# A change to a kernel

A Trainium2 kernel in raw Bass. Each change is traced through the code before it is run; then its result is given, and at the end why.

## The inputs

From the reference program:

~~~python
kernel_name = 'mk_conv_attn_hybrid_d2_conv_nchw512_r2_a7524b'
~~~

The reference program's inputs, by name, type and shape:

~~~text
x: float32 [2, 256, 32, 32]
L0_conv_norm_w: float32 [256]
L0_conv_norm_b: float32 [256]
L0_conv_wq: float32 [256, 256]
L0_conv_bq: float32 [256]
L0_conv_wk: float32 [256, 256]
L0_conv_bk: float32 [256]
L0_conv_wv: float32 [256, 256]
L0_conv_bv: float32 [256]
L0_conv_wp: float32 [256, 256]
L0_conv_bp: float32 [256]
L1_attn_Wq: float32 [256, 256]
L1_attn_bq: float32 [256]
L1_attn_Wk: float32 [256, 256]
L1_attn_bk: float32 [256]
L1_attn_Wv: float32 [256, 256]
L1_attn_bv: float32 [256]
L1_attn_Wo: float32 [256, 256]
L1_attn_bo: float32 [256]
L1_ffn_Wg: float32 [256, 8]
L1_ffn_bg: float32 [8]
L1_ffn_W1: float32 [8, 256, 384]
L1_ffn_b1: float32 [8, 384]
L1_ffn_W2: float32 [8, 384, 256]
L1_ffn_b2: float32 [8, 256]
~~~

## The kernel

This version passes the check below. Parts that the changes do not touch are left out, as marked.

~~~python
from contextlib import ExitStack
import numpy as np
import concourse.bass as bass
from concourse import mybir
ALU = mybir.AluOpType
ACT = mybir.ActivationFunctionType
AX_X = mybir.AxisListType.X
F32 = mybir.dt.float32
F16 = mybir.dt.float16
U32 = mybir.dt.uint32
P = 128
B = 2
C = 256
CC = C // P
N = 1024
NT = N // P
# ... lines 17 to 22 stand in the diff
E = 8
H = 384
HC = H // P
T = B * N
TT = T // P
# ... lines 28 to 31 left out
SPEC_SCALE = 1.0 / 32
ODD, EVEN = 4 * HALF, 2 * QUARTER
TAB = ODD + 2 * EVEN
# ... lines 35 to 37 left out
def dft_constants():
    k = np.arange(P)
    def rows(freq, length, last):
# ... lines 41 to 43 left out
        weight = np.full(len(freq), 2.0)
# ... lines 45 to 56 left out
    def inverse(parts):
        return np.stack(parts, 1).reshape(P, -1)
    fwd = np.concatenate([forward(o0 + o1, HALF), forward(e, QUARTER), forward(z, QUARTER)], 1)
    inv = np.concatenate([inverse(io0 + io1), inverse(ie), inverse(iz)], 1)
# ... lines 61 to 74 left out
    const16 = np.concatenate([np.eye(P), p[:, None] < p[None, :], np.ones((P, P)), np.tile(p, (P, 1)), token, token], 1)
# ... lines 76 to 81 left out
def conv_attn_moe_kernel(nc, g, out):
    with ExitStack() as ctx:
        def sb(name, shape, dt=F32):
            return ctx.enter_context(nc.sbuf_tensor(name, shape, dt))
        def sem(name):
            return ctx.enter_context(nc.semaphore(name))
        def view(region, at_kb, dims, dt):
            size = int(np.prod(dims)) * (2 if dt == F32 else 1)
            flat = region[:, int(at_kb * 512):int(at_kb * 512) + size]
            if dt == F32:
                flat = flat.bitcast(F32)
            names = "abc"[:len(dims)]
            return flat.rearrange(f"p ({' '.join(names)}) -> p {' '.join(names)}", **dict(zip(names[1:], dims[1:]))) \
                if len(dims) > 1 else flat
        ps = ctx.enter_context(nc.psum_tensor("ps", [P, 8, 512], F32))
# ... lines 97 to 107 left out
        dc_row = sb("dc_row", [1, P])
        half_neg = sb("half_neg", [P, NT])
        def odd(tab, k):
            return tab[:, 512 * k:512 * (k + 1)]
        def even(tab, which, k):
            o = ODD + which * EVEN + QUARTER * k
            return tab[:, o:o + QUARTER]
        late = sb("late", [P, 12 * 1024], F16)
# ... lines 116 to 121 left out
        A = [view(prep, 2 + i, [CC, C], F16) for i in range(2)]
        UW = [view(prep, 4 + 1.25 * i, [CC, C + 1], F16) for i in range(2)]
        gq = sb("gq", [P, CC])
        bo16 = [sb(f"bo16_{i}", [1, C], F16)[:, :] for i in "hl"]
        ub_all = view(late, 16, [C + 1], F32)
        qkvW = [sb(f"qkvW_{i}", [P, CC, 3 * C], F16) for i in "hl"]
        woW = [sb(f"woW_{i}", [P, CC, C], F16) for i in "hl"]
# ... lines 129 to 131 left out
        qkv_row = sb("qkv_row", [1, 3 * C])
        bg_all = sb("bg_all", [P, E])
        l0 = sb("l0", [P, 24 * 1024], F16)
# ... lines 135 to 140 left out
        inv32 = view(l0, 24, [TAB], F32)
        inv = [sb("inv_hi_sb", [P, TAB], F16), sb("inv_lo_sb", [P, TAB], F16)]
        tiles = sb("tiles", [P, 8 * 1024], F16)
# ... lines 144 to 146 left out
        u = [sb(f"u_{i}", [P, 2, C], F16) for i in "hl"]
        sm = sb("sm", [P, 5, B * NT])
        t1 = sb("t1", [P, B, NT, C])
        tst = sb("tst", [P, NT, 6])
        tmv = sb("tmv", [P, NT, 2])
        trs = sb("trs", [P, 3, NT])
        work = sb("work", [P, 8 * 1024], F16)
# ... lines 154 to 157 left out
        xhat = [view(work, 8 + 4 * i, [CC, N], F16) for i in range(2)]
        fold = [view(l0, 16, [4, C], F32), view(tiles, 0, [4, C], F32)]
        prod = [[view(l0, 16 + 4 * i, [4, C], F32) for i in range(2)], [view(work, 4 * i, [4, C], F32) for i in range(2)]]
        prod_pool = [[view(l0, 4 * i, [4, C], F32) for i in range(2)], [view(work, 8 + 4 * i, [4, C], F32) for i in range(2)]]
        cross_pool = [prod_pool[0], [view(tiles, 4 * i, [4, C], F32) for i in range(2)]]
# ... lines 163 to 184 stand in the diff
        EXTRAS_A = {1: "gn1", 2: "gn1", 3: "attnW0", 4: "attnW1", 5: "attnW2", 6: "G1_0_0", 7: "attnW3", 8: "G1_0_1", 9: "G1_1_1",
                    14: "D0_0", 15: "D0_1"}
        EXTRAS_B = {1: "G0_0_1", 2: "G0_1_1", 6: "G1_1_0", 14: "D0_0", 15: "D0_1"}
        def step_fills(n):
# ... lines 189 to 192 left out
                    ring(extras[n], 1, "V", int(extras[n] != "gn1"))
        for args in [("gn0", 1, "V"), ("wpT", 1, "V"), ("gn0", 1, "V"), ("A", 1, "V", 1), ("small", 1, "V"),
                     ("UW", 1, "V", 1), ("G0_0_0", 1, "V", 1), ("G0_1_0", 1, "V", 1), ("U0", 1, "V")]:
            ring(*args)
# ... lines 197 to 206 stand in the diff
                return RING0[f]
            return RING1[f % 2] if f < PHASE2 else RING2[(f - PHASE2) % 8]
        def bank(f):
            return ps[:, bank_of(f), :]
# ... lines 211 to 214 left out
        filled, v_taken, a_taken, high_made = sem("filled"), sem("v_taken"), sem("a_taken"), sem("high_made")
        sums_full, sums_taken = sem("sums_full"), sem("sums_taken")
        def fills(name):
            return [f for f, (_, _, n) in enumerate(RING) if n == name]
        def wait_taken(eng, f):
            eng.wait_ge(v_taken if RING[f][0] == "V" else a_taken, taken_count(f))
# ... lines 221 to 223 left out
        x_in = [sem(f"x_in{q}") for q in range(B * CC)]
# ... lines 225 to 230 left out
        spec_ready, peak_ready, exp_ready, weight_ready = (sem(n) for n in ("spec_ready", "peak_ready", "exp_ready", "weight_ready"))
        y_ready, y_high, y_low = sem("y_ready"), sem("y_high"), sem("y_low")
        cx_half, cx_high, cx_low0, cx_low1 = sem("cx_half"), sem("cx_high"), sem("cx_low0"), sem("cx_low1")
# ... lines 234 to 240 left out
        ACTV = nc.scalar.activation
        V, PL, PE = nc.vector, nc.gpsimd, nc.tensor
# ... lines 243 to 246 left out
        const16 = late_consts[:, 0:2 * P + TT].bitcast(F16)
        ident16, before, all_ones, iota128 = (const16[:, k * P:(k + 1) * P] for k in range(4))
# ... lines 249 to 367 left out
        def _(pool):
# ... lines 369 to 372 left out
            for n, name in enumerate(["bq", "bk", "bv"]):
                pool.dma_start(qkv_row[:, n * C:(n + 1) * C], g[f"L1_attn_{name}"].rearrange("(a n) -> a n", a=1)).then_inc(late_in, 16)
            pool.wait_ge(consts_made, 2)
            def group_root(b):
                wait_taken(pool, fills(f"gn{b}")[1])
                PL.tensor_tensor(gn[:, 3, b * CC:(b + 1) * CC], gn[:, 5, b * CC:(b + 1) * CC], half_neg[:, 0:CC], ALU.pow).then_inc(root_ready, 1)
            group_root(0)
            pool.wait_ge(h0_high, 1)
            PL.tensor_tensor(h[0][1][:, 0, :], h32[:, 0, :], h[0][0][:, 0, :], ALU.subtract).then_inc(h0_low, 1)
            def rstd(n):
                pool.wait_ge(var_ready, n + 1)
                PL.tensor_tensor(trs[:, 1, :], trs[:, 0, :], half_neg[:, :], ALU.pow).then_inc(rstd_ready, 1)
            for n in range(B * NT):
                if n == 2:
                    group_root(1)
                if n in (4, 5):
                    k = n - 4
                    pool.wait_ge(h1_high, k + 1)
                    PL.tensor_tensor(h[1][1][:, k, :], h32[:, k, :], h[1][0][:, k, :], ALU.subtract).then_inc(h1_low, 1)
# ... lines 392 to 394 left out
                PL.tensor_tensor(Pt[1][:, n % 2, :], prob[:, n % 2, :], Pt[0][:, n % 2, :], ALU.subtract).then_inc(p_low, 1)
                if n == 9:
                    rstd(0)
            def expert_low(n):
                pool.wait_ge(we_high, n + 1)
                o = (n % 2) * 2 * CC * H
                PL.tensor_tensor(experts[:, E - 1 - n // 2, o + CC * H:o + 2 * CC * H], stage[n % 2],
# ... lines 402 to 438 stand in the diff
            pool.wait_ge(row_out, 16 * B)
            pool.wait_ge(idx_ready, 1)
            for i in range(TILES + 8):
# ... lines 442 to 451 left out
            for n, q in enumerate(POOL_PAIRS):
                pool.wait_ge(weighed, n + 1)
                js = slice(2 * q, 2 * q + 2)
                PL.tensor_tensor(ygot[:, 0, js, :], ygot[:, 0, js, :], ygot[:, 1, js, :], ALU.add).then_inc(pool_added, 1)
                pool.wait_ge(pool_added, n + 1)
                PL.tensor_tensor(tt[:, js, :], tt[:, js, :], ygot[:, 0, js, :], ALU.add).then_inc(pool_combined, 1)
        @block.scalar
        def _(act):
# ... lines 460 to 465 left out
            def make_high(f, dst, src, **kw):
                act.wait_ge(filled, f + 1)
                ACTV(dst, src, ACT.Identity, **kw).then_inc(high_made, 1)
            def take(f, dst, src, **kw):
                act.wait_ge(filled, f + 1)
                ACTV(dst, src, ACT.Identity, **kw).then_inc(a_taken, 1)
# ... lines 472 to 475 left out
            def normalise(b):
# ... lines 477 to 479 left out
                for k in range(CC):
                    q = b * CC + k
                    ACTV(h32[:, k, :], x_sb[b][:, k, :], ACT.Identity, bias=gn[:, 7, q:q + 1],
                         scale=gn[:, 6, q:q + 1]).then_inc(h32_ready, 1)
            def z_high(b, m, half):
                wait_taken(act, FIRST["small"])
# ... lines 486 to 491 left out
            def with_bias(b, k):
                act.wait_ge(h32_ready, b * CC + k + 1)
                ACTV(x_sb[b][:, k, :], x_sb[b][:, k, :], ACT.Identity, bias=cols[:, BP, k:k + 1]).then_inc(x_biased, 1)
            def take_tokens(b):
                act.wait_ge(sums_full, NT * (b + 1))
                for j in range(0, NT, 2):
                    ACTV(t1[:, b, j:j + 2, :], psV[:, j:j + 2, :], ACT.Identity).then_inc(sums_taken, 1)
            def token_norm():
                act.wait_ge(xshift_ready, 1)
                act.wait_ge(sums_taken, NT // 2)
                for j in range(NT):
                    last = ACTV(xn[:, j, :], t1[:, 0, j, :], ACT.Identity, bias=trs[:, 2, j:j + 1], scale=trs[:, 1, j:j + 1])
                last.then_inc(xn_ready, 1)
            def xf_hi_part(b, i):
# ... lines 506 to 540 stand in the diff
                    wait_taken(act, fills("gate0")[1])
                o = (n % 2) * 2 * CC * H
                ACTV(experts[:, E - 1 - n // 2, o:o + CC * H], stage[n % 2], ACT.Identity).then_inc(we_high, 1)
            def normal_rows(b):
                act.wait_ge(shift_ready, b + 1)
                for j in range(NT):
                    last = ACTV(rows[b][:, j, :], t1[:, b, j, :], ACT.Identity, bias=trs[:, 2, j:j + 1], scale=trs[:, 1, j:j + 1])
                last.then_inc(yn_ready, 1)
            def turned_tokens(b, parts=range(4)):
                for k in parts:
                    f = fills(f"YT{b}")[k]
                    take(f, tT[b][:, :, k * 2 * P:(k + 1) * 2 * P], bank(f).rearrange("p (k t) -> p k t", k=CC))
# ... lines 553 to 561 left out
            for n in range(B * NT):
# ... lines 563 to 565 left out
                ACTV(prob[:, n % 2, :], psS, ACT.Exp, bias=sm[:, 2, n:n + 1], accum_out=sm[:, 3, n:n + 1]).then_inc(s_exp, 1)
# ... lines 567 to 571 left out
                ACTV(Pt[0][:, n % 2, :], prob[:, n % 2, :], ACT.Identity).then_inc(p_high, 1)
# ... lines 573 to 578 left out
                if n in (3, 4):
                    act.wait_ge(h32_ready, CC + n - 2)
                    ACTV(h[1][0][:, n - 3, :], h32[:, n - 3, :], ACT.Identity).then_inc(h1_high, 1)
# ... lines 582 to 597 left out
                    x_high(0, n - 14)
            def out_bias_high():
                act.wait_ge(late_in, 16 * 5)
# ... lines 601 to 633 stand in the diff
            ACTV(gt[:, 1, :], gt[:, 0, :], ACT.Exp).then_inc(gexp_ready, 1)
            act.wait_ge(hot_ready, 1)
            for c in range(2):
                last = ACTV(onehot_t[:, c * TT:(c + 1) * TT, TILES:], hot[:, c * TT:(c + 1) * TT, :], ACT.Identity, scale=float(c + 1))
# ... lines 638 to 642 left out
            def take_gathered(s):
# ... lines 644 to 646 left out
                ACTV(xT[0][:, s % 3, :], psx[s % 2], ACT.Identity).then_inc(xt_high, 1)
            def hidden_values(s):
# ... lines 649 to 652 left out
                for m in range(HC):
                    last = ACTV(hf[:, s % 3, m * P:(m + 1) * P], psh[s % 2][:, m * P:(m + 1) * P], ACT.Gelu,
                                bias=b1_sb[:, bass.ds(e, 1), m])
# ... lines 656 to 659 left out
                ACTV(hh[0][:, s % 3, :], hf[:, s % 3, :], ACT.Identity).then_inc(hid_high, 1)
# ... lines 661 to 673 left out
            for n, q in enumerate(TURN_ORDER):
# ... lines 675 to 677 left out
                ks = slice(0, 1 if n == 7 else CC)
                ACTV(out_part(q)[:, ks, :], out_bank(n)[:, ks, :], ACT.Identity).then_inc(out_taken, 1)
        @block.vector
        def _(dve):
            steps = [0]
            def step(ins):
                steps[0] += 1
                ins.then_inc(v_step, 1)
                dve.wait_ge(v_step, steps[0])
            def full(f):
                dve.wait_ge(filled, f + 1)
# ... lines 689 to 788 left out
            def token_stats(b, done=0):
                step(token_moments(b, range(done, NT)))
                token_variance()
            def norm_shift():
                dve.wait_ge(rstd_ready, 1)
                V.scalar_tensor_tensor(out=trs[:, 2, :], in0=tmv[:, :, 0], scalar=-1.0, in1=trs[:, 1, :],
                                       op0=ALU.mult, op1=ALU.mult).then_inc(xshift_ready, 1)
# ... lines 796 to 801 left out
            def token_shift(b):
                dve.wait_ge(rstd_ready, B + b + 1)
                V.scalar_tensor_tensor(out=trs[:, 2, :], in0=tmv[:, :, 0], scalar=-1.0, in1=trs[:, 1, :],
                                       op0=ALU.mult, op1=ALU.mult).then_inc(shift_ready, 1)
            def fold_odd(b):
                V.tensor_tensor(xf32[b][:, 0:4, :], xn[:, 0:4, :], xn[:, 4:8, :], ALU.subtract)
            def fold_sum(b):
                V.tensor_tensor(fold[b], xn[:, 0:4, :], xn[:, 4:8, :], ALU.add).then_inc(xf32_ready, 1)
            def fold_even(b):
# ... lines 811 to 813 left out
                V.tensor_tensor(x32[:, 6:8, :], fold[b][:, 0:2, :], fold[b][:, 2:4, :], ALU.add).then_inc(xf32_ready, 1)
            def xf_low(b, i):
                part = slice(4 * i, 4 * i + 4)
                dve.wait_ge(xf_high, 2 * b + i + 1)
                V.tensor_tensor(xf[1][:, part, :], xf32[b][:, part, :], xf[0][:, part, :], ALU.subtract).then_inc(xf_ready, 1)
            def x_low(b, m, k):
                f = fills(f"D{b}_{m}")[k]
                s = slice(k * 512, (k + 1) * 512)
# ... lines 822 to 828 stand in the diff
                        step(V.tensor_tensor(pr, qk[:, qi::2, 0:C][:, a, :], qk[:, ki::2, C:2 * C][:, a, :], ALU.mult))
                        V.tensor_reduce(cs[:, n, ah], pr.rearrange("p a (h d) -> p (a h) d", d=DK), AX_X, ALU.add)
                    for n in range(2):
                        dve.wait_ge(crossed, 4 * b + 2 * half + n + 1)
                        last = V.tensor_reduce(cs[:, 2 + n, ah], cross_pool[b][n][:, a, :].rearrange("p a (h d) -> p (a h) d", d=DK), AX_X, ALU.add)
                if 1 not in halves:
# ... lines 835 to 851 stand in the diff
                V.tensor_tensor(ep[:, 1, :], ev[:, 0, :], bank(fe)[hs, 0:QUARTER], ALU.subtract).then_inc(v_taken, 1)
                wait_taken(dve, fe)
                full(fo)
                V.tensor_tensor(corr[:, 0:HALF], ep.rearrange("p a b -> p (a b)"), bank(fo)[hs, :], ALU.add)
                V.tensor_tensor(corr[:, HALF:N], ep.rearrange("p a b -> p (a b)"), bank(fo)[hs, :], ALU.subtract).then_inc(v_taken, 1)
                wait_taken(dve, fo)
                step(V.max(top[:, 0:8], corr))
# ... lines 859 to 875 stand in the diff
                V.tensor_tensor(fd[:, 2 * q:3 * q], sums[:, 0:q], sums[:, q:2 * q], ALU.subtract)
                step(V.tensor_tensor(fd[:, 3 * q:4 * q], sums[:, 0:q], sums[:, q:2 * q], ALU.add))
                step(V.tensor_copy(wT[0][:, :], fd))
                V.tensor_tensor(wT[1][:, :], fd, wT[0][:, :], ALU.subtract).then_inc(v_taken, 1)
            def out_bias_low():
                dve.wait_ge(bo_high, 1)
# ... lines 882 to 892 stand in the diff
                step(V.tensor_tensor(w[0], m, pairs[:, :, 1, :], ALU.mult))
                step(V.tensor_tensor(w[1], pairs[:, :, 1, :], w[0], ALU.subtract))
                step(V.tensor_tensor(w[3], w[2], w[1], ALU.add))
# ... lines 896 to 902 left out
                V.tensor_copy(wh[:, 4, :].rearrange("p (a h) -> p a h", h=HEADS), w[0]).then_inc(wh_ready, 1)
                V.tensor_tensor(pr[0], vr, wide(pairs[:, :, 0, :]), ALU.mult)
                dve.wait_ge(vi_weighed, 2 * b + 1)
                step(V.tensor_tensor(pr[1], vr, wide(w[0]), ALU.mult))
                V.tensor_tensor(yr, pr[0], heads(prod_pool[b][0]), ALU.subtract).then_inc(y_ready, 1)
                dve.wait_ge(vi_weighed, 2 * b + 2)
# ... lines 909 to 916 stand in the diff
                    full(fe)
                    step(V.tensor_copy(ehalf[b][:, m, 0:QUARTER], bank(fe)[:, QUARTER:512]))
                    e0 = ehalf[b][:, m, 0:QUARTER]
                    V.tensor_tensor(ehalf[b][:, m, QUARTER:HALF], e0, bank(fe)[:, 0:QUARTER], ALU.add)
                    V.tensor_tensor(ehalf[b][:, m, HALF:HALF + QUARTER], e0, bank(fe)[:, 0:QUARTER], ALU.subtract).then_inc(v_taken, 1)
                    wait_taken(dve, fe)
                    full(fo)
                    ee = ehalf[b][:, m, QUARTER:HALF + QUARTER]
                    first = V.tensor_tensor(cx32[:, m, 0:HALF], ee, bank(fo), ALU.add)
                    if m == 1:
                        first.then_inc(cx_half, 1)
                    V.tensor_tensor(cx32[:, m, HALF:N], ee, bank(fo), ALU.subtract).then_inc(v_taken, 1)
                if 1 not in ms:
# ... lines 930 to 936 stand in the diff
                    full(f)
                    V.scalar_tensor_tensor(out=t1[:, b, j, :], in0=bank(f)[:, 0:C], scalar=1.0 / (N * SPEC_SCALE),
                                           in1=t1[:, b, j, :], op0=ALU.mult, op1=ALU.add).then_inc(v_taken, 1)
                    if stats and j:
                        wait_taken(dve, fills(f"O{b}")[j - 1])
                        V.bn_stats(tst[:, j - 1, :], t1[:, b, j - 1, :])
                wait_taken(dve, f)
            def gate_take(b):
                for half, f in enumerate(fills(f"gate{b}")):
                    full(f)
                    js = slice(b * NT + half * NT // 2, b * NT + (half + 1) * NT // 2)
                    V.tensor_copy(sc[:, js, :], bank(f)[:, 0:NT // 2 * E].rearrange("p (j e) -> p j e", e=E)).then_inc(v_taken, 1)
# ... lines 949 to 1121 left out
            token_stats(1)
            token_norm(1)
            fold_odd(1)
            fold_sum(1)
# ... lines 1126 to 1154 stand in the diff
            token_stats(1, NT - 1)
            token_shift(1)
            gate_take(1)
            gate_order(1)
# ... lines 1159 to 1174 left out
        def _(pe):
            at = [0]
            def fill(name):
                f = at[0]
                at[0] += 1
                assert RING[f][2] == name
                if f < len(RING0):
                    if RING0[f] in RING0[:f]:
                        wait_taken(pe, f - 2)
                elif f < PHASE2 + 2:
                    wait_taken(pe, f - 2)
                elif f < PHASE2 + 4:
                    pe.wait_ge(s_exp, B * NT)
                elif f < PHASE2 + 8:
                    pe.wait_ge(sums_taken, (NT // 2) * B)
                else:
                    wait_taken(pe, f - 8)
                return bank(f)
            def product(dst, parts, more=()):
                seq = []
                for (lh, ll), (rh, rl) in parts:
                    seq += [(lh, rh), (lh, rl), (ll, rh)]
                seq += list(more)
                for n, (lhs, rhs) in enumerate(seq):
                    last = PE.matmul(dst, lhs, rhs, start=(n == 0), stop=(n == len(seq) - 1))
                return last
            def hl(pair, *ix):
                return tuple(t[ix] for t in pair)
            S = slice(None)
# ... lines 1204 to 1265 left out
            def residual(b):
# ... lines 1267 to 1269 left out
                else:
                    wait_taken(pe, FIRST["UW"])
# ... lines 1272 to 1284 left out
            def spectra_odd(b, m):
                pe.wait_ge(fwd_in, 32)
                pe.wait_ge(xf_ready, 2 * b + 1)
                cs_ = slice(m * P, (m + 1) * P)
                product(fill(f"D{b}_{m}"), [(hl(xf, S, k, cs_), tuple(odd(t, k) for t in fwd)) for k in range(4)]).then_inc(filled, 1)
            def spectra_even(b, m):
                pe.wait_ge(xf_ready, 2 * b + 2)
                cs_ = slice(m * P, (m + 1) * P)
                dst = fill(f"D{b}_{m}")
                for which in range(2):
# ... lines 1295 to 1339 stand in the diff
                pe.wait_ge(y_low, 2 * b + 2)
                for m in range(CC):
                    cs_ = slice(m * P, (m + 1) * P)
# ... lines 1343 to 1358 stand in the diff
                dst = fill(f"YT{b}")
                for m in range(CC):
                    for a in range(2):
                        last = PE.transpose(dst[:, m * 2 * P + a * P:m * 2 * P + (a + 1) * P], t1[:, b, 2 * k + a, m * P:(m + 1) * P], ident)
                last.then_inc(filled, 1)
            def gate(b, half):
                wait_taken(pe, FIRST["wgm"])
                wait_taken(pe, fills(f"YT{b}")[2 * half + 1])
# ... lines 1367 to 1372 left out
                last.then_inc(filled, 1)
# ... lines 1374 to 1413 left out
            for n in range(B * NT):
# ... lines 1415 to 1437 left out
                if n in (1, 2):
                    project_queries(0, n - 1, 1)
                if n == 6:
                    project_queries(1, 1, 0)
# ... lines 1442 to 1470 stand in the diff
            for k in range(1, 4):
                turn_tokens(1, k)
            gate(1, 0)
# ... lines 1474 to 1480 stand in the diff
            PE.matmul(dst[:, 0:TT * E], before, oh[:, 2, :], start=True, stop=True)
            PE.matmul(dst[:, TT * E:2 * TT * E], all_ones, oh[:, 2, :], start=True, stop=True).then_inc(filled, 1)
            keep_awake(20)
# ... lines 1484 to 1491 left out
            last.then_inc(filled, 1)
# ... lines 1493 to 1539 left out
~~~

## The check

Each version is built for the chip and then run in the instruction-level simulator with its race detector on. The run must end, and the outputs must be finite and agree with the reference within bounds. A version can fail by a data race, a semaphore race, a deadlock, NaN or inf, wrong values, a read of memory that it has not written, or a refusal by the build. The simulator fills memory that was never written with NaN and refuses most reads of bytes that still belong to an earlier tile. The race detector takes semaphore waits and drains, with what follows from them, as order. Queue order serves between TensorE's matmuls and transposes, except in the row-tile case below; on another engine it does not order a compute instruction's write after an earlier compute instruction's read, whatever the distance. It also counts as data races, when nothing orders them, two engines on one PSUM bank and 32-partition quadrant, reads included; two matmuls from different row tiles of one tiling mode into one bank and quadrant; and two Pool instructions in which different Q7 cores both read or both write the same 16 partitions, the cores being counted from each operand's start partition. A wait on an engine's compute instruction covers its earlier compute instructions. Most reads of SBUF or PSUM bytes last written under another tensor's name are refused, padding included.

## Change 1, to the kernel above

~~~diff
--- before.py
+++ after.py
@@ -17,6 +17,7 @@
 HALF = N // 2
 QUARTER = N // 4
 HEADS = 8
+ROWS = B * HEADS
 DK = C // HEADS
 TOPK = int(2 * np.log(N))
 GROUP = C // 32
@@ -163,22 +164,21 @@
         qk = sb("qk", [P, NT, 2 * C])
         val = [sb(f"val{b}", [P, NT, C]) for b in range(B)]
         cs = sb("cs", [P, 8, 4 * HEADS])
-        spec = sb("spec", [P, 2, 4 * HEADS])
-        dspace = [[view(l0, 4 * i, [N], F32) for i in range(4)], [view(tiles, 4 * i, [N], F32) for i in range(4)]]
-        even32 = [view(l0, 16, [4, QUARTER], F32), view(work, 0, [4, QUARTER], F32)]
-        top = sb("top", [HEADS, 24])
-        wT = [sb(f"wT_{i}", [P, NT * HEADS], F16) for i in "hl"]
-        by_sum = sb("by_sum", [HEADS, HEADS])
-        w32 = cs[:, :, :].rearrange("p a b -> p (a b)")
+        spec = sb("spec", [P, 2, 4 * ROWS])
+        dspace = [view(l0, 4 * i, [N], F32) for i in range(3)]
+        even32 = view(l0, 16, [4, QUARTER], F32)
+        top = sb("top", [ROWS, 24])
+        wT = [sb(f"wT_{i}", [P, NT * ROWS], F16) for i in "hl"]
+        by_sum = sb("by_sum", [ROWS, ROWS])
+        w32 = view(l0, 12, [10 * NT * ROWS // 4], F32)
         wh = sb("wh", [P, 5, 4 * HEADS])
-        wh_raw = sb("wh_raw", [P, NT * HEADS])
+        wh_raw = sb("wh_raw", [P, NT * ROWS])
         Y32 = view(late, 0, [NT, C], F32)
-        Y = [view(late, 8 + 4 * i, [NT, C], F16) for i in range(2)]
+        Y = [[view(late, 8 + 4 * i, [NT, C], F16) for i in range(2)], [view(tiles, 8 + 4 * i, [NT, C], F16) for i in range(2)]]
         cx32 = view(late, 0, [CC, N], F32)
-        cx = [view(late, 16 + 4 * i, [CC, N], F16) for i in range(2)]
+        cx = [[view(late, 16 + 4 * i, [CC, N], F16) for i in range(2)], [view(tiles, 4 * i, [CC, N], F16) for i in range(2)]]
         ehalf = [view(l0, 16, [CC, 3 * QUARTER], F32), view(work, 0, [CC, 3 * QUARTER], F32)]
         RING, FIRST = [], {}
-        SPLIT = 3
         def ring(name, n, taker, high=0):
             FIRST.setdefault(name, len(RING))
             RING.extend([(taker, high, name)] * n)
@@ -197,10 +197,10 @@
         for n in range(B * NT):
             step_fills(n)
         PHASE2 = len(RING)
-        for args in [("Q0", 2 * NT, "A"), ("D1_0", 2, "V", 1), ("D1_1", 2, "V", 1), ("C0", 2, "V"), ("Q1", 2 * SPLIT, "A"),
-                     ("wgm", 1, "V"), ("T0", 1, "V"), ("W0", 1, "V"), ("Q1", 2 * (NT - SPLIT), "A"), ("I0", 4, "V"), ("C1", 2, "V"),
-                     ("O0", 8, "V"), ("T1", 1, "V"), ("W1", 1, "V"), ("YT0", 4, "A"), ("gate0", 2, "V"), ("I1", 4, "V"), ("O1", 4, "V"),
-                     ("YT1", 1, "A"), ("O1", 4, "V"), ("YT1", 3, "A"), ("gate1", 2, "V"), ("rank", 1, "V"), ("perm", 1, "V")]:
+        for args in [("Q0", 1, "A"), ("V0", 1, "A")] * NT + [
+                ("D1_0", 2, "V", 1), ("D1_1", 2, "V", 1), ("Q1", NT, "A"), ("V1", NT // 2, "A"), ("C", 2, "V"), ("V1", NT // 2, "A"),
+                ("wgm", 1, "V"), ("T", 1, "V"), ("W", 1, "V"), ("I0", 4, "V"), ("I1", 4, "V"), ("O0", 8, "V"), ("YT0", 4, "A"), ("gate0", 2, "V"),
+                ("O1", 4, "V"), ("YT1", 1, "A"), ("O1", 4, "V"), ("YT1", 3, "A"), ("gate1", 2, "V"), ("rank", 1, "V"), ("perm", 1, "V")]:
             ring(*args)
         def bank_of(f):
             if f < len(RING0):
@@ -402,37 +402,34 @@
                                  experts[:, E - 1 - n // 2, o:o + CC * H], ALU.subtract).then_inc(we_low, 1)
             def cross_products(b):
                 for half in range(2):
-                    wait_taken(pool, fills(f"Q{b}")[NT * (half + 1) - 1])
+                    wait_taken(pool, fills(f"Q{b}")[NT // 2 * (half + 1) - 1])
                     a = slice(2 * half, 2 * half + 2)
                     for n, (qi, ki) in enumerate([(1, 0), (0, 1)]):
                         PL.tensor_tensor(cross_pool[b][n][:, a, :], qk[:, qi::2, 0:C][:, a, :], qk[:, ki::2, C:2 * C][:, a, :], ALU.mult).then_inc(crossed, 1)
             def weigh_imaginary(b):
                 pool.wait_ge(wh_ready, b + 1)
+                wait_taken(pool, fills(f"V{b}")[NT - 1])
                 vi = val[b][:, 1::2, :].rearrange("p a (h d) -> p a h d", d=DK)
                 for n, row in enumerate((4, 3)):
                     w = wh[:, row, :].rearrange("p (a h) -> p a h", h=HEADS).unsqueeze(3).to_broadcast([P, 4, HEADS, DK])
                     PL.tensor_tensor(prod_pool[b][n].rearrange("p a (h d) -> p a h d", d=DK), vi, w, ALU.mult).then_inc(vi_weighed, 1)
             def context_low(b):
                 pool.wait_ge(cx_high, 3 * b + 1)
-                PL.tensor_tensor(cx[1][:, 0, :], cx32[:, 0, :], cx[0][:, 0, :], ALU.subtract).then_inc(cx_low0, 1)
+                PL.tensor_tensor(cx[b][1][:, 0, :], cx32[:, 0, :], cx[b][0][:, 0, :], ALU.subtract).then_inc(cx_low0, 1)
             rstd(1)
             cross_products(0)
+            cross_products(1)
+            for n in range(8):
+                expert_low(n)
             weigh_imaginary(0)
-            cross_products(1)
-            for n in range(2):
-                expert_low(n)
+            weigh_imaginary(1)
             context_low(0)
-            for n in range(2, 4):
-                expert_low(n)
-            for n in range(4, 8):
-                expert_low(n)
-            weigh_imaginary(1)
             for n in range(8, 10):
                 expert_low(n)
-            rstd(2)
+            context_low(1)
             for n in range(10, 12):
                 expert_low(n)
-            context_low(1)
+            rstd(2)
             for n in range(12, 2 * E):
                 expert_low(n)
             rstd(3)
@@ -506,35 +503,36 @@
                 act.wait_ge(xf32_ready, 2 * b + i + 1)
                 part = slice(4 * i, 4 * i + 4)
                 ACTV(xf[0][:, part, :], xf32[b][:, part, :], ACT.Identity).then_inc(xf_high, 1)
-            def take_qkv(b, chunks=range(NT)):
-                for k in range(2 * chunks[0], 2 * chunks[-1] + 2):
-                    f = fills(f"Q{b}")[k]
-                    if k == 0 and b:
-                        act.wait_ge(spec_ready, b)
-                    dst = qk[:, k // 2, :] if k % 2 == 0 else val[b][:, k // 2, :]
-                    take(f, dst, bank(f)[:, 0:512 if k % 2 == 0 else 256])
-            def delays(b):
-                act.wait_ge(peak_ready, b + 1)
-                ACTV(dspace[b][2][0:HEADS, :], dspace[b][0][0:HEADS, :], ACT.Exp, bias=top[:, 16:17], scale=1.0 / (N * DK)).then_inc(exp_ready, 1)
+            def take_products(name, k):
+                f = fills(name)[k]
+                if name == "Q1" and k == 0:
+                    act.wait_ge(spec_ready, 1)
+                if name[0] == "Q":
+                    take(f, qk[:, k, :], bank(f)[:, 0:512])
+                else:
+                    take(f, val[int(name[1])][:, k, :], bank(f)[:, 0:256])
+            def delays():
+                act.wait_ge(peak_ready, 1)
+                ACTV(dspace[2][0:ROWS, :], dspace[0][0:ROWS, :], ACT.Exp, bias=top[:, 16:17], scale=1.0 / (N * DK)).then_inc(exp_ready, 1)
             def y_hi(b):
                 for i in range(2):
                     act.wait_ge(y_ready, 2 * b + i + 1)
-                    ACTV(Y[0][:, i::2, :], Y32[:, i::2, :], ACT.Identity).then_inc(y_high, 1)
+                    ACTV(Y[b][0][:, i::2, :], Y32[:, i::2, :], ACT.Identity).then_inc(y_high, 1)
             def cx_hi(b):
                 wait_taken(act, FIRST[f"I{b}"] + 1)
-                ACTV(cx[0][:, 0, :], cx32[:, 0, :], ACT.Identity).then_inc(cx_high, 1)
+                ACTV(cx[b][0][:, 0, :], cx32[:, 0, :], ACT.Identity).then_inc(cx_high, 1)
                 for i, half in enumerate((slice(0, HALF), slice(HALF, N))):
                     if i == 0:
                         act.wait_ge(cx_half, b + 1)
                     else:
                         wait_taken(act, FIRST[f"I{b}"] + 3)
-                    ACTV(cx[0][:, 1, half], cx32[:, 1, half], ACT.Identity).then_inc(cx_high, 1)
+                    ACTV(cx[b][0][:, 1, half], cx32[:, 1, half], ACT.Identity).then_inc(cx_high, 1)
             def expert_high(n):
                 act.wait_ge(stage_in[n % 2], 16 * (n // 2 + 1))
                 if n == 0:
                     act.wait_ge(sums_full, B * NT)
                 if n == 4:
-                    act.wait_ge(filled, FIRST["C1"] + 2)
+                    act.wait_ge(filled, FIRST["C"] + 2)
                 if n == 8:
                     act.wait_ge(cx_low1, 2)
                 if n == 12:
@@ -601,33 +599,38 @@
                 act.wait_ge(filled, FIRST[f"U{B * NT - 1}"] + 1)
                 ACTV(bo16[0], bo_row[:, :], ACT.Identity, scale=N * SPEC_SCALE).then_inc(bo_high, 1)
             take_tokens(1)
-            take_qkv(0, range(6))
+            for k in range(6):
+                take_products("Q0", k)
+                take_products("V0", k)
             xf_hi_part(1, 0)
             xf_hi_part(1, 1)
-            take_qkv(0, range(6, NT))
+            for k in range(6, NT):
+                take_products("Q0", k)
+                take_products("V0", k)
             out_bias_high()
             x_high(1, 0)
             x_high(1, 1)
-            delays(0)
-            take_qkv(1, range(5))
-            y_hi(0)
-            take_qkv(1, range(5, NT))
-            for n in range(2):
+            for k in range(NT):
+                take_products("Q1", k)
+            for k in range(NT):
+                take_products("V1", k)
+            for n in range(4):
                 expert_high(n)
-            cx_hi(0)
-            for n in range(2, 4):
-                expert_high(n)
-            delays(1)
+            delays()
             for n in range(4, 8):
                 expert_high(n)
-            turned_tokens(0)
+            y_hi(0)
             y_hi(1)
-            for n in range(8, 12):
+            cx_hi(0)
+            for n in range(8, 10):
                 expert_high(n)
             cx_hi(1)
+            for n in range(10, 12):
+                expert_high(n)
+            turned_tokens(0)
+            normal_rows(0)
             for n in range(12, 2 * E):
                 expert_high(n)
-            normal_rows(0)
             turned_tokens(1)
             normal_rows(1)
             act.wait_ge(gate_ready, 1)
@@ -822,7 +825,7 @@
                 low(f, xhat[1][:, m, s], bank(f), xhat[0][:, m, s])
             def cross_spectrum(b, halves=range(2)):
                 for half in halves:
-                    wait_taken(dve, fills(f"Q{b}")[NT * (half + 1) - 1])
+                    wait_taken(dve, fills(f"Q{b}")[NT // 2 * (half + 1) - 1])
                     a, ah = slice(2 * half, 2 * half + 2), slice(2 * half * HEADS, (2 * half + 2) * HEADS)
                     for n, (qi, ki) in enumerate([(0, 0), (1, 1)]):
                         pr = prod[b][n][:, a, :]
@@ -835,17 +838,20 @@
                     return
                 step(last)
                 rr, ii, ir, ri = (cs[:, n, :] for n in range(4))
+                def chunks(ap):
+                    return ap.rearrange("p (a h) -> p a h", h=HEADS)
+                mine = [spec[:, n, :].rearrange("p (a r) -> p a r", r=ROWS)[:, :, b * HEADS:(b + 1) * HEADS] for n in range(2)]
                 step(V.tensor_tensor(cs[:, 4, :], pair_mask, ii, ALU.mult))
-                V.tensor_tensor(spec[:, 0, :], rr, cs[:, 4, :], ALU.add)
+                V.tensor_tensor(mine[0], chunks(rr), chunks(cs[:, 4, :]), ALU.add)
                 V.tensor_tensor(cs[:, 5, :], ii, cs[:, 4, :], ALU.subtract)
                 step(V.tensor_tensor(cs[:, 6, :], ir, ri, ALU.subtract))
                 step(V.tensor_tensor(cs[:, 7, :], pair_mask, cs[:, 6, :], ALU.mult))
-                V.tensor_tensor(spec[:, 1, :], cs[:, 7, :], cs[:, 5, :], ALU.add).then_inc(spec_ready, 1)
-            def delays(b):
-                hs = slice(0, HEADS)
-                corr, left, weight = (t[hs, :] for t in dspace[b][0:3])
-                fe, fo = FIRST[f"C{b}"], FIRST[f"C{b}"] + 1
-                ev, ep = even32[b][hs, 0:2, :], even32[b][hs, 2:4, :]
+                V.tensor_tensor(mine[1], chunks(cs[:, 7, :]), chunks(cs[:, 5, :]), ALU.add).then_inc(spec_ready, 1)
+            def delays():
+                hs = slice(0, ROWS)
+                corr, left, weight = (t[hs, :] for t in dspace)
+                fe, fo = fills("C")
+                ev, ep = even32[hs, 0:2, :], even32[hs, 2:4, :]
                 full(fe)
                 step(V.tensor_copy(ev[:, 0, :], bank(fe)[hs, QUARTER:512]))
                 V.tensor_tensor(ep[:, 0, :], ev[:, 0, :], bank(fe)[hs, 0:QUARTER], ALU.add)
@@ -859,17 +865,17 @@
                 V.tensor_scalar(top[:, 16:17], top[:, 0:1], -1.0 / (N * DK), None, ALU.mult).then_inc(peak_ready, 1)
                 step(V.match_replace(left, top[:, 0:8], corr, -3.0e38))
                 step(V.max(top[:, 8:16], left))
-                dve.wait_ge(exp_ready, b + 1)
+                dve.wait_ge(exp_ready, 1)
                 step(V.scalar_tensor_tensor(out=left, in0=corr, scalar=top[:, TOPK - 1:TOPK], in1=weight, op0=ALU.is_ge, op1=ALU.mult,
                                             accum_out=top[:, 17:18]))
                 step(V.reciprocal(top[:, 18:19], top[:, 17:18]))
                 V.tensor_scalar(by_sum[:, :], ident[hs, hs], top[:, 18:19], None, ALU.mult).then_inc(weight_ready, 1)
-            def w_fold(b):
-                f = FIRST[f"T{b}"]
+            def w_fold():
+                f = FIRST["T"]
                 full(f)
-                w = w32[:, 0:NT * HEADS]
-                step(V.tensor_copy(w, bank(f)[:, 0:NT * HEADS]))
-                q = NT * HEADS // 4
+                w = w32[:, 0:NT * ROWS]
+                step(V.tensor_copy(w, bank(f)[:, 0:NT * ROWS]))
+                q = NT * ROWS // 4
                 fd, sums = w32[:, 4 * q:8 * q], w32[:, 8 * q:10 * q]
                 V.tensor_tensor(fd[:, 0:2 * q], w[:, 0:2 * q], w[:, 2 * q:4 * q], ALU.subtract)
                 step(V.tensor_tensor(sums, w[:, 0:2 * q], w[:, 2 * q:4 * q], ALU.add))
@@ -882,11 +888,13 @@
                 V.scalar_tensor_tensor(out=bo16[1], in0=bo_row[:, :], scalar=N * SPEC_SCALE, in1=bo16[0],
                                        op0=ALU.mult, op1=ALU.subtract).then_inc(bo_ready, 1)
             def apply_delays(b):
-                f = FIRST[f"W{b}"]
-                full(f)
-                V.tensor_scalar(wh_raw[:, :], bank(f)[:, 0:NT * HEADS], SPEC_SCALE, None, ALU.mult).then_inc(v_taken, 1)
-                wait_taken(dve, f)
-                pairs = wh_raw[:, :].rearrange("p (a i h) -> p a i h", i=2, h=HEADS)
+                if b == 0:
+                    f = FIRST["W"]
+                    full(f)
+                    V.tensor_scalar(wh_raw[:, :], bank(f)[:, 0:NT * ROWS], SPEC_SCALE, None, ALU.mult).then_inc(v_taken, 1)
+                    wait_taken(dve, f)
+                wait_taken(dve, fills(f"V{b}")[NT - 1])
+                pairs = wh_raw[:, :].rearrange("p (a i r) -> p a i r", i=2, r=ROWS)[:, :, :, b * HEADS:(b + 1) * HEADS]
                 m = pair_mask.rearrange("p (a h) -> p a h", h=HEADS)
                 w = [wh[:, n, :].rearrange("p (a h) -> p a h", h=HEADS) for n in range(4)]
                 V.tensor_tensor(w[2], m, pairs[:, :, 0, :], ALU.mult)
@@ -909,8 +917,10 @@
                 V.tensor_tensor(yi, pr[1], heads(prod_pool[b][1]), ALU.add).then_inc(y_ready, 1)
                 for i in range(2):
                     dve.wait_ge(y_high, 2 * b + i + 1)
-                    V.tensor_tensor(Y[1][:, i::2, :], Y32[:, i::2, :], Y[0][:, i::2, :], ALU.subtract).then_inc(y_low, 1)
+                    V.tensor_tensor(Y[b][1][:, i::2, :], Y32[:, i::2, :], Y[b][0][:, i::2, :], ALU.subtract).then_inc(y_low, 1)
             def inverse(b, ms=range(CC)):
+                if b:
+                    dve.wait_ge(cx_low0, b)
                 for m in ms:
                     fe = FIRST[f"I{b}"] + 2 * m
                     fo = fe + 1
@@ -930,7 +940,7 @@
                     return
                 for i, half in enumerate((slice(0, HALF), slice(HALF, N))):
                     dve.wait_ge(cx_high, 3 * b + 2 + i)
-                    V.tensor_tensor(cx[1][:, 1, half], cx32[:, 1, half], cx[0][:, 1, half], ALU.subtract).then_inc(cx_low1, 1)
+                    V.tensor_tensor(cx[b][1][:, 1, half], cx32[:, 1, half], cx[b][0][:, 1, half], ALU.subtract).then_inc(cx_low1, 1)
             def add_attention(b, stats=False):
                 for j in range(NT):
                     f = fills(f"O{b}")[j]
@@ -1126,29 +1136,27 @@
             fold_even(1)
             xf_low(1, 0)
             xf_low(1, 1)
-            cross_spectrum(0)
-            for m in range(CC):
-                for k in range(2):
-                    x_low(1, m, k)
-            delays(0)
+            cross_spectrum(0, (0,))
+            for k in range(2):
+                x_low(1, 0, k)
+            cross_spectrum(0, (1,))
+            for k in range(2):
+                x_low(1, 1, k)
             out_bias_low()
+            cross_spectrum(1)
+            delays()
             f = FIRST["wgm"]
             full(f)
             V.tensor_tensor(wg_sb[:, :, :], wg_sb[:, :, :], bank(f)[:, 0:E].unsqueeze(1).to_broadcast([P, CC, E]), ALU.subtract).then_inc(v_taken, 1)
-            w_fold(0)
+            w_fold()
             apply_delays(0)
-            cross_spectrum(1)
+            apply_delays(1)
             inverse(0)
-            delays(1)
-            add_attention(0)
-            w_fold(1)
-            for j in range(0, 6):
-                V.bn_stats(tst[:, j, :], t1[:, 0, j, :])
-            apply_delays(1)
+            inverse(1)
+            add_attention(0, stats=True)
+            token_stats(0, NT - 1)
             gate_take(0)
-            token_stats(0, 6)
             token_shift(0)
-            inverse(1)
             gate_order(0)
             add_attention(1, stats=True)
             dve.wait_ge(yn_ready, 1)
@@ -1295,45 +1303,44 @@
                     last = product(dst[:, which * QUARTER:(which + 1) * QUARTER],
                                    [(hl(xf, S, 4 + 2 * which + k, cs_), tuple(even(t, which, k) for t in fwd)) for k in range(2)])
                 last.then_inc(filled, 1)
-            def project(b, chunks=range(NT)):
+            def project(b, j, part):
                 pe.wait_ge(late_in, 16 * 5)
                 wait_taken(pe, fills(f"D{b}_1")[1])
-                for j in chunks:
-                    for lo, n in ((0, 512), (512, 256)):
-                        more = [(dc_row[:, :], qkv_row[:, lo:lo + n])] if j == 6 else []
-                        product(fill(f"Q{b}")[:, 0:n], [(hl(xhat, S, k, slice(j * P, (j + 1) * P)), hl(qkvW, S, k, slice(lo, lo + n))) for k in range(CC)],
-                                more).then_inc(filled, 1)
-            def correlate(b):
+                lo, n = (0, 512) if part == "Q" else (512, 256)
+                more = [(dc_row[:, :], qkv_row[:, lo:lo + n])] if j == 6 else []
+                product(fill(f"{part}{b}")[:, 0:n], [(hl(xhat, S, k, slice(j * P, (j + 1) * P)), hl(qkvW, S, k, slice(lo, lo + n))) for k in range(CC)],
+                        more).then_inc(filled, 1)
+            def correlate():
                 pe.wait_ge(inv32_in, 16)
-                pe.wait_ge(spec_ready, b + 1)
+                pe.wait_ge(spec_ready, B)
                 def sp_(chunk):
-                    return spec[:, chunk % 2, (chunk // 2) * HEADS:(chunk // 2 + 1) * HEADS]
-                dst = fill(f"C{b}")
+                    return spec[:, chunk % 2, (chunk // 2) * ROWS:(chunk // 2 + 1) * ROWS]
+                dst = fill("C")
                 for which in range(2):
                     for k in range(2):
-                        last = PE.matmul(dst[0:HEADS, which * QUARTER:(which + 1) * QUARTER], sp_(4 + 2 * which + k),
+                        last = PE.matmul(dst[0:ROWS, which * QUARTER:(which + 1) * QUARTER], sp_(4 + 2 * which + k),
                                          even(inv32, which, k), start=(k == 0), stop=(k == 1))
                 last.then_inc(filled, 1)
-                dst = fill(f"C{b}")
+                dst = fill("C")
                 for k in range(4):
-                    last = PE.matmul(dst[0:HEADS, :], sp_(k), odd(inv32, k), start=(k == 0), stop=(k == 3))
+                    last = PE.matmul(dst[0:ROWS, :], sp_(k), odd(inv32, k), start=(k == 0), stop=(k == 3))
                 last.then_inc(filled, 1)
-            def weight_spectrum(b):
-                pe.wait_ge(weight_ready, b + 1)
-                dst = fill(f"T{b}")
+            def weight_spectrum():
+                pe.wait_ge(weight_ready, 1)
+                dst = fill("T")
                 for j in range(NT):
-                    last = PE.matmul(dst[:, j * HEADS:(j + 1) * HEADS], dspace[b][1][0:HEADS, j * P:(j + 1) * P], by_sum[:, :], start=True, stop=True)
+                    last = PE.matmul(dst[:, j * ROWS:(j + 1) * ROWS], dspace[1][0:ROWS, j * P:(j + 1) * P], by_sum[:, :], start=True, stop=True)
                 last.then_inc(filled, 1)
-                wait_taken(pe, FIRST[f"T{b}"])
-                dst = fill(f"W{b}")
+                wait_taken(pe, FIRST["T"])
+                dst = fill("W")
                 for j in range(NT):
                     if j < 4:
                         ks = [(k, tuple(odd(t, k)[:, j * P:(j + 1) * P] for t in fwd)) for k in range(4)]
                     else:
                         which = (j - 4) // 2
                         ks = [(4 + 2 * which + k, tuple(even(t, which, k)[:, (j % 2) * P:(j % 2 + 1) * P] for t in fwd)) for k in range(2)]
-                    last = product(dst[:, j * HEADS:(j + 1) * HEADS],
-                                   [(tab, hl(wT, S, slice(k * HEADS, (k + 1) * HEADS))) for k, tab in ks])
+                    last = product(dst[:, j * ROWS:(j + 1) * ROWS],
+                                   [(tab, hl(wT, S, slice(k * ROWS, (k + 1) * ROWS))) for k, tab in ks])
                 last.then_inc(filled, 1)
             def inverse(b):
                 pe.wait_ge(inv_in, 32)
@@ -1343,16 +1350,16 @@
                     dst = fill(f"I{b}")
                     for which in range(2):
                         last = product(dst[:, which * QUARTER:(which + 1) * QUARTER],
-                                       [(hl(Y, S, 4 + 2 * which + k, cs_), tuple(even(t, which, k) for t in inv)) for k in range(2)])
+                                       [(hl(Y[b], S, 4 + 2 * which + k, cs_), tuple(even(t, which, k) for t in inv)) for k in range(2)])
                     last.then_inc(filled, 1)
-                    product(fill(f"I{b}"), [(hl(Y, S, k, cs_), tuple(odd(t, k) for t in inv)) for k in range(4)]).then_inc(filled, 1)
+                    product(fill(f"I{b}"), [(hl(Y[b], S, k, cs_), tuple(odd(t, k) for t in inv)) for k in range(4)]).then_inc(filled, 1)
             def out_project(b, chunks=range(NT)):
                 pe.wait_ge(cx_low0, b + 1)
                 pe.wait_ge(bo_ready, 1)
                 for j in chunks:
                     if j in (0, NT // 2):
                         pe.wait_ge(cx_low1, 2 * b + 1 + 2 * j // NT)
-                    product(fill(f"O{b}")[:, 0:C], [(hl(cx, S, k, slice(j * P, (j + 1) * P)), hl(woW, S, k, S)) for k in range(CC)],
+                    product(fill(f"O{b}")[:, 0:C], [(hl(cx[b], S, k, slice(j * P, (j + 1) * P)), hl(woW, S, k, S)) for k in range(CC)],
                             [(ones[:, :], t) for t in bo16]).then_inc(filled, 1)
             def turn_tokens(b, k):
                 wait_taken(pe, fills(f"O{b}")[2 * k + 1])
@@ -1442,29 +1449,33 @@
                 if n in (14, 15):
                     spectra_even(0, n - 14)
             sum_values(B * NT - 1)
-            project(0)
+            for j in range(NT):
+                project(0, j, "Q")
+                project(0, j, "V")
             for m in range(CC):
                 spectra_odd(1, m)
                 spectra_even(1, m)
-            correlate(0)
-            project(1, range(SPLIT))
+            for j in range(NT):
+                project(1, j, "Q")
+            for j in range(NT // 2):
+                project(1, j, "V")
+            correlate()
+            for j in range(NT // 2, NT):
+                project(1, j, "V")
             pe.wait_ge(consts_made, 2)
             pe.wait_ge(ffn_in, 48)
             dst = fill("wgm")
             for k in range(CC):
                 last = PE.matmul(dst[:, 0:E], mean_of_all[:, :], wg_sb[:, k, :], start=(k == 0), stop=(k == CC - 1))
             last.then_inc(filled, 1)
-            weight_spectrum(0)
-            project(1, range(SPLIT, NT))
+            weight_spectrum()
             inverse(0)
-            correlate(1)
+            inverse(1)
             out_project(0)
-            weight_spectrum(1)
             for k in range(4):
                 turn_tokens(0, k)
             gate(0, 0)
             gate(0, 1)
-            inverse(1)
             out_project(1, range(4))
             turn_tokens(1, 0)
             out_project(1, range(4, NT))
@@ -1474,7 +1485,7 @@
             gate(1, 1)
             def keep_awake(n):
                 for _ in range(n):
-                    PE.matmul(ps[:, 2, :], ident16, const16[:, 0:4 * P], start=True, stop=True)
+                    PE.matmul(bank(fills("YT1")[-1]), ident16, const16[:, 0:4 * P], start=True, stop=True)
             keep_awake(8)
             pe.wait_ge(choice_ready, 1)
             dst = fill("rank")
~~~

### Trace

1. The hunks in order.
   - `ROWS = B * HEADS` = 16.
   - `spec`, `top`, `wT`, `by_sum`, `wh_raw` widen to 16 rows. `dspace`, `even32` become single views of `l0`. `w32` moves from `cs` to `l0` at 12 KB. `Y[1]`, `cx[1]` appear in `tiles`. `SPLIT` goes.
   - The ring after `PHASE2` is reordered, with Q and V as separate fills.
   - Pool: `cross_products` indices, a V wait in `weigh_imaginary`, `cx[b]`, a new call order.
   - ScalarE: `take_products`, one `delays`, `Y[b]`, `cx[b]`, `FIRST["C"]`, a new order.
   - VectorE: strided `spec` writes, one `delays` and `w_fold`, `apply_delays` slices, a `cx_low0` wait in `inverse`, a new order.
   - TensorE: `project` by part, one `correlate`, one `weight_spectrum`, per-batch `Y`/`cx`, a new order, and a new bank for `keep_awake`.

2. Ring against fills. Offsets from PHASE2: Q0/V0 alternating 0–15, D1_0 16–17, D1_1 18–19, Q1 20–27, V1 28–31, C 32–33, V1 34–37, wgm 38, T 39, W 40, I0 41–44, I1 45–48, O0 49–56, YT0 57–60, gate0 61–62, O1 63–66, YT1 67, O1 68–71, YT1 72–74, gate1 75–76, rank 77, perm 78. TensorE calls run in this order, so `assert RING[f][2] == name` holds. The V entries (D1_0, D1_1, C, wgm, T, W, I0, I1, O0, gate0, O1, gate1, rank, perm) match VectorE order. The A takers (Q0/V0, Q1, V1, YT0, YT1) match ScalarE order. Counts agree.

3. Can the fills deadlock? TensorE offset 16 waits for offset 8 (Q0_4), among the six chunks taken first. ScalarE then waits in `xf_hi_part(1, ...)` on VectorE folds, which need no Q0. Q1_0 on ScalarE waits `spec_ready` 1, given after `cross_spectrum(0,(1,))`, which needs Q0_7 and `crossed` 4; both precede it. `correlate` waits `spec_ready` 2, needing Q1_7 taken and `crossed` 8; Pool runs `cross_products(1)` right after batch 0, before any expert work. V1_4..7 come after C, and `expert_high(0)` follows them. No cycle here.

4. Second half of the waits. Pool does `expert_low(0..7)` before `weigh_imaginary(0)`; ScalarE does `expert_high(0..3)`, `delays`, `expert_high(4..7)` before `y_hi(0)`. `expert_high(4)` needs C filled, already met. `expert_high(8)` needs `cx_low1` 2, which `inverse(0)` gives after `cx_hi(0)`, earlier on ScalarE. VectorE `inverse(1)` needs `cx_low0` 1: Pool's `context_low(0)` follows the weighings and needs only `cx_high` 1. Pool then needs `expert_high(9)`, then `cx_high` 4 from `cx_hi(1)`, then `expert_high(11)`, then var_ready 3 for `rstd(2)`. TensorE reaches `out_project(0)` after `inverse(1)`, needing `y_low` 4. `turned_tokens(0)` precedes `normal_rows(0)`, so gate0 and `shift_ready` can come. `yn_ready` 1 then frees `token_stats(1, NT - 1)`. It closes. The stage loads' own waits are left out.

5. Is shared `Y32`/`cx32` overwritten early? `late` 0–8 KB holds both for both batches. `apply_delays(0)` waits `y_high` 2, so ScalarE is done. Its own subtracts read `Y32`; VectorE order alone does not protect the next write, but `step(V.tensor_tensor(w[0], ...))` in `apply_delays(1)` waits on a later instruction and so covers them. After `apply_delays(1)`, `y_high` 4 has been waited for, and `step(V.tensor_copy(ehalf...))` precedes the first `cx32` write. For `inverse(1)`, ScalarE's reads end with `cx_high` 3, Pool's with `dve.wait_ge(cx_low0, b)`, VectorE's own with the next `step`. Ordered.

6. `wh` stays one buffer. Pool reads rows 4 and 3; VectorE waits `vi_weighed` 1 and 2 inside `apply_delays(0)` before returning. The write of `w[2]` in the next call follows stepped reads. `prod_pool[1]` lies on `xhat` at `work` 8–16 KB; Pool waits V1_7 taken, and V1_7 is the last projection to read `xhat`. The batch 1 `xhat` writes by ScalarE and VectorE wait for D1 to be filled, which follows all of `project(0, ...)`.

7. `l0` map. `dspace` 0–12 KB, `w32` 320 floats = 1280 B at 12–13.25 KB, `even32` 16–20, `prod[0]` 16–24, `ehalf[0]` 16–22, `inv32` 24–36, `prod_pool[0]` 0–8. `weigh_imaginary(0)` writes 0–8 KB after `wh_ready`, hence after T was filled and taken: TensorE's read of `dspace[1]` is over, and ScalarE's use of `dspace[2]` ended with `exp_ready`. The VectorE uses are separated by steps. The definition of `experts` is left out; if it is `l0` in 6 KB pieces from the top, n=4..7 need `inv32` free (the C wait), n=8..11 need `ehalf[0]` free (`cx_low1` 2) and `w32` was finished long before, n=12 waits gate0. Consistent.

8. `tiles` map. `cross_pool[1]` 0–8, `cx[1]` 0–8, `Y[1]` 8–16, 16 KB in all, in bounds. VectorE ends its `cross_pool[1]` reads before `spec_ready` 2; `cx[1]` is written only after I1, many waits later. `Y[1]` is written by ScalarE and VectorE before TensorE's read under `y_low` 4. Where `tT` and `rows` live is left out; the prior code put `dspace[1]` in `tiles` until `weight_spectrum(1)`, so a `tT[0]` there cannot be excluded, but nothing printed shows it.

9. Indices. `spec` is (a, r) with r=16; batch b writes columns 8b..8b+7 of each a; `sp_(chunk)` reads 16 columns at `(chunk // 2) * ROWS`, both batches. C fills partitions 0–15. T: K=16, 8×16=128 columns, times the 16×16 diagonal. `w_fold`: q=32, so 2q = 4 chunks of 16 make the odd part, and the slices at 2q and 3q are chunks 4–5 and 6–7, as `wT` is read by `k * ROWS`. `pairs` splits (a,i,r) = 4·2·16 = 128 and takes the batch columns. All values land where read, and `val[1]` is guarded by the V1_7 wait.

10. `cs` is written again by `cross_spectrum(1)` after the unstepped `spec` write of batch 0; the first `step(... pr ...)` covers that read. For statistics, `add_attention(0, stats=True)` does j=0..6 and `token_stats(0, NT - 1)` does 7.

11. `keep_awake` writes the bank at offset 74. Is ScalarE still reading it? `gate(1, 1)` waits `fills("YT1")[3]` taken, before `keep_awake(8)`. gate1, rank and perm are at 75–78, so 74 shares a slot of eight with none (2 against 3, 4, 5, 6). The old bank 2 would depend on `RING2`, not shown; the new form follows the ring. The Trainium skill's PSUM page makes a bank and quadrant touched by two engines at once an error; here a filler matmul never meets a reader, given distinct `RING2` banks.

12. Weighing. Riskiest is `cx32` rewritten by `inverse(1)` while Pool may read it; `dve.wait_ge(cx_low0, b)` closes it. The residual doubt is unseen aliases of `tiles` and unseen uses of old names. The forecast is a pass.

Verdict before the run: it passes the check (chance of passing: 77 in 100).

### Result

The version passed the check. It also gave the right result on a Trainium2 chip.

## Why change 1 passed

A near version failed with a data race:

~~~text
PsumBankConflict: PSUM bank conflict (core 0): DVE READ(ps) and the earlier PE WRITE(ps) both use PSUM bank 2, partitions 0-31, and nothing orders them: the earlier instruction is PE instruction #1474 and engine DVE is only synchronized with PE instructions through #1466.
Prior Instruction I-6873 :  PE Matmult out=[dt.float32@ps_set+1024:[[4096, 128], [1, 512]]] in=[dt.float16@uT_set:[[1028, 128], [1, 512]], dt.float16@uT_set:[[1028, 128], [1, 128]]] start_tensor_calc=True stop_tensor_calc=True tile_size=(128, 128) tile_position=(0, 0) 
[cut]
~~~

From that version to this one:

~~~diff
--- before.py
+++ after.py
@@ -1486,5 +1486,5 @@
             def keep_awake(n):
                 for _ in range(n):
-                    PE.matmul(ps[:, 2, :], ident16, const16[:, 0:4 * P], start=True, stop=True)
+                    PE.matmul(bank(fills("YT1")[-1]), ident16, const16[:, 0:4 * P], start=True, stop=True)
             keep_awake(8)
             pe.wait_ge(choice_ready, 1)
~~~

The easiest place to break was the filler in `keep_awake`. The reordered ring moves the late fills: `gate1` goes from offsets 79–80 past `PHASE2` to 75–76, `rank` from 81 to 77. A filler fixed at `ps[:, 2, :]` does not follow them.

The near version kept that line. Its message has VectorE reading bank 2 while ordered only through PE #1466, and PE #1474 writing bank 2. The gap of eight matches `keep_awake(8)` after `gate(1, 1)`, so the read is likely `gate_take(1)` on the second `gate1` fill; a `rank` read beside the eighth matmul of `keep_awake(20)` would fit too. `RING2` is left out, so the message alone shows that such a fill now sits on bank 2.

The passing line is `PE.matmul(bank(fills("YT1")[-1]), ...)`. That fill is offset 74, slot 2 of eight; `gate1`, `rank` and `perm` hold slots 3 to 6. Its ScalarE reader is done, because `gate(1, 1)` waits for `fills("YT1")[3]`. In the old kernel `gate1` and `rank` held slots 7, 0 and 1; that bank 2 was none of theirs is inferred from that kernel's pass, since `RING2` is left out.

The deciding rule, that two engines may not meet unordered on one bank and quadrant, is in the message and the Trainium skill's PSUM page.

The trace in hindsight. Step 11 decided it: it asked about the filler's bank, placed `YT1`'s last fill in slot 2 against 3, 4, 5 and 6, and found the wait in `gate(1, 1)`. It rested on distinct `RING2` entries, which are left out. Step 12 ranked the `cx32` rewrite as riskiest; the near run instead shows the filler bank to be the place that broke.

Step 7 guessed the layout of `experts` and step 8 left `tT` and `rows` open; the pass, in the simulator and on the chip, shows no failure from either. Step 4 left the stage loads' waits unseen; the run ended, so no deadlock followed.

To carry over. When a change reorders a ring of PSUM banks, check every matmul that names a bank by a fixed number against the fills that now land there; the filler is safe on a bank whose last reader has already been waited for and which no later fill in use shares.
